# Second-block layer norm: channel mean folded into the expert output weights, their bias and the residual matrix, with the per-step mean subtraction removed

A Trainium2 kernel in raw Bass, reviewed for correctness before it was run.

## The reference

~~~python
import numpy as np
import jax
import jax.numpy as jnp
def _softmax(x, axis=-1):
    return jax.nn.softmax(x, axis=axis)
def _gelu(x):
    return jax.nn.gelu(x, approximate=True)
def _silu(x):
    return jax.nn.silu(x)
def _sigmoid(x):
    return jax.nn.sigmoid(x)
def _layernorm(x, axis=-1, eps=1e-05):
    m = jnp.mean(x, axis=axis, keepdims=True)
    v = jnp.var(x, axis=axis, keepdims=True)
    return (x - m) / jnp.sqrt(v + eps)
def _scatter_add(tgt, idx, src, axis=0):
    return tgt.at[idx].add(src)
def _segment_sum(src, seg, n):
    return jax.ops.segment_sum(src, seg, n)
kernel_name = 'mk_vit_tower_postln_d1_tok_img256_r4_0890c2'
def setup_inputs(seed: int=0):
    np.random.seed(seed)
    _w = jnp.asarray
    def _rec_inputs():
        import jax
        import jax.numpy as jnp
        _rk = jax.random.key(seed)
        x = -0.000125008 + 0.999885 * jax.random.normal(jax.random.fold_in(_rk, 1), (128, 64, 64, 64), jnp.float32)
        return x
    x = _rec_inputs()
    def _L0_tok_setup():
        import jax, jax.numpy as jnp
        import numpy as np
        B, C, H, W = (32, 64, 64, 64)
        STRIDE, HEADS = (4, 8)
        def _ln(x, w, b):
            mu = x.mean(-1, keepdims=True)
            var = ((x - mu) ** 2).mean(-1, keepdims=True)
            return (x - mu) * jax.lax.rsqrt(var + 1e-05) * w + b
        key = jax.random.key(seed)
        ks = jax.random.split(key, 4)
        return {'features': jax.random.normal(ks[0], (B, C, H, W), dtype=jnp.float32), 'ln_q_w': jnp.ones((C,), jnp.float32), 'ln_q_b': jnp.zeros((C,), jnp.float32), 'Wq': jax.random.normal(ks[1], (C, C), dtype=jnp.float32) * 0.02, 'ln_kv_w': jnp.ones((C,), jnp.float32), 'ln_kv_b': jnp.zeros((C,), jnp.float32), 'Wkv': jax.random.normal(ks[2], (2 * C, C), dtype=jnp.float32) * 0.02, 'proj_w': jax.random.normal(ks[3], (C, C), dtype=jnp.float32) * 0.02, 'proj_b': jnp.zeros((C,), jnp.float32), 'conv_stride': STRIDE, 'num_heads': HEADS}
    _L0_tok_all = _L0_tok_setup()
    _L0_tok_in = {k: v for k, v in _L0_tok_all.items() if k in ('ln_q_w', 'ln_q_b', 'Wq', 'ln_kv_w', 'ln_kv_b', 'Wkv', 'proj_w', 'proj_b')}
    del _L0_tok_all
    def _L0_attn_setup():
        import jax, jax.numpy as jnp
        import numpy as np
        import math
        CHUNK = 128
        def _build_slopes(n):
            def p2(n):
                start = 2.0 ** (-2.0 ** (-(math.log2(n) - 3)))
                return [start ** (i + 1) for i in range(n)]
            if math.log2(n).is_integer():
                s = p2(n)
            else:
                c = 2 ** math.floor(math.log2(n))
                s = p2(c) + p2(2 * c)[0::2][:n - c]
            return np.asarray(s, dtype=np.float32)
        def _lightning_attn(q, k, v, slopes):
            b, h, l, d = q.shape
            n = l // CHUNK
            s = slopes.reshape(h, 1, 1)
            pos = jnp.arange(CHUNK, dtype=q.dtype)
            diff = pos[:, None] - pos[None, :]
            mask = jnp.where(diff >= 0, jnp.exp(-s * diff), 0.0)[None]
            q_dec = jnp.exp(-slopes[:, None] * pos)[None, :, :, None]
            k_dec = jnp.exp(-slopes[:, None] * (CHUNK - pos))[None, :, :, None]
            blk = jnp.exp(-slopes * CHUNK).reshape(1, h, 1, 1)
            qc = q.reshape(b, h, n, CHUNK, d).transpose(2, 0, 1, 3, 4)
            kc = k.reshape(b, h, n, CHUNK, d).transpose(2, 0, 1, 3, 4)
            vc = v.reshape(b, h, n, CHUNK, d).transpose(2, 0, 1, 3, 4)
            def step(S, xs):
                qi, ki, vi = xs
                scores = jnp.einsum('bhcd,bhed->bhce', qi, ki) * mask
                intra = jnp.einsum('bhce,bhed->bhcd', scores, vi)
                inter = jnp.einsum('bhcd,bhde->bhce', qi * q_dec, S)
                S_new = blk * S + jnp.einsum('bhcd,bhce->bhde', ki * k_dec, vi)
                return (S_new, intra + inter)
            S0 = jnp.zeros((b, h, d, d), q.dtype)
            _, o = jax.lax.scan(step, S0, (qc, kc, vc))
            return o.transpose(1, 2, 0, 3, 4).reshape(b, h, l, d)
        key = jax.random.key(seed)
        k1, k2, k3 = jax.random.split(key, 3)
        b, l, c, h = (8, 4096, 64, 8)
        x = jax.random.normal(k1, (b, l, c), dtype=jnp.float32)
        w_qkv = jax.random.normal(k2, (c, 3 * c), dtype=jnp.float32) * 0.02
        w_proj = jax.random.normal(k3, (c, c), dtype=jnp.float32) * 0.02
        b_proj = jnp.zeros((c,), dtype=jnp.float32)
        slopes = jnp.asarray(_build_slopes(h))
        return {'x': x, 'w_qkv': w_qkv, 'w_proj': w_proj, 'b_proj': b_proj, 'slopes': slopes}
    _L0_attn_all = _L0_attn_setup()
    _L0_attn_in = {k: v for k, v in _L0_attn_all.items() if k in ('w_qkv', 'w_proj', 'b_proj', 'slopes')}
    del _L0_attn_all
    def _L0_ffn_setup():
        import jax, jax.numpy as jnp
        import numpy as np
        NUM_EXPERTS = 8
        TOP_K = 2
        B, S, D = (8, 2048, 64)
        def _moe(tokens, router_w, w1, b1, w2, b2):
            N = tokens.shape[0]
            E = router_w.shape[0]
            logits = tokens.astype(jnp.float32) @ router_w.astype(jnp.float32).T
            probs = jax.nn.softmax(logits, axis=-1)
            rw, re = jax.lax.top_k(probs, TOP_K)
            if TOP_K > 1:
                rw = rw / jnp.maximum(rw.sum(-1, keepdims=True), 1e-12)
            rw = rw.astype(tokens.dtype)
            combine = jnp.zeros((N, E), tokens.dtype).at[jnp.arange(N)[:, None], re].set(rw)
            out = tokens
            for e in range(E):
                h = jax.nn.gelu(tokens @ w1[e] + b1[e], approximate=False)
                y = h @ w2[e] + b2[e]
                out = out + combine[:, e:e + 1] * y
            return out
        key = jax.random.key(seed)
        ks = jax.random.split(key, 4)
        scale = 1.0 / np.sqrt(D).astype(np.float32)
        return {'input_embeddings': jax.random.normal(ks[0], (B, S, D), jnp.float32), 'router_w': jax.random.normal(ks[1], (NUM_EXPERTS, D), jnp.float32) * scale, 'w1': jax.random.normal(ks[2], (NUM_EXPERTS, D, D), jnp.float32) * scale, 'b1': jnp.zeros((NUM_EXPERTS, D), jnp.float32), 'w2': jax.random.normal(ks[3], (NUM_EXPERTS, D, D), jnp.float32) * scale, 'b2': jnp.zeros((NUM_EXPERTS, D), jnp.float32)}
    _L0_ffn_all = _L0_ffn_setup()
    _L0_ffn_in = {k: v for k, v in _L0_ffn_all.items() if k in ('router_w', 'w1', 'b1', 'w2', 'b2')}
    del _L0_ffn_all
    return {'x': x, 'L0_tok_ln_q_w': _L0_tok_in['ln_q_w'], 'L0_tok_ln_q_b': _L0_tok_in['ln_q_b'], 'L0_tok_Wq': _L0_tok_in['Wq'], 'L0_tok_ln_kv_w': _L0_tok_in['ln_kv_w'], 'L0_tok_ln_kv_b': _L0_tok_in['ln_kv_b'], 'L0_tok_Wkv': _L0_tok_in['Wkv'], 'L0_tok_proj_w': _L0_tok_in['proj_w'], 'L0_tok_proj_b': _L0_tok_in['proj_b'], 'L0_attn_w_qkv': _L0_attn_in['w_qkv'], 'L0_attn_w_proj': _L0_attn_in['w_proj'], 'L0_attn_b_proj': _L0_attn_in['b_proj'], 'L0_attn_slopes': _L0_attn_in['slopes'], 'L0_ffn_router_w': _L0_ffn_in['router_w'], 'L0_ffn_w1': _L0_ffn_in['w1'], 'L0_ffn_b1': _L0_ffn_in['b1'], 'L0_ffn_w2': _L0_ffn_in['w2'], 'L0_ffn_b2': _L0_ffn_in['b2']}
def reference(x, L0_tok_ln_q_w, L0_tok_ln_q_b, L0_tok_Wq, L0_tok_ln_kv_w, L0_tok_ln_kv_b, L0_tok_Wkv, L0_tok_proj_w, L0_tok_proj_b, L0_attn_w_qkv, L0_attn_w_proj, L0_attn_b_proj, L0_attn_slopes, L0_ffn_router_w, L0_ffn_w1, L0_ffn_b1, L0_ffn_w2, L0_ffn_b2):
    import jax
    import jax.numpy as jnp
    def _L0_tok_ref(features, ln_q_w, ln_q_b, Wq, ln_kv_w, ln_kv_b, Wkv, proj_w, proj_b, conv_stride, num_heads):
        import jax, jax.numpy as jnp
        import numpy as np
        B, C, H, W = (32, 64, 64, 64)
        STRIDE, HEADS = (4, 8)
        def _ln(x, w, b):
            mu = x.mean(-1, keepdims=True)
            var = ((x - mu) ** 2).mean(-1, keepdims=True)
            return (x - mu) * jax.lax.rsqrt(var + 1e-05) * w + b
        s = conv_stride
        b, c, hh, ww = features.shape
        h, w = (hh // s, ww // s)
        hw, n, d = (h * w, s * s, c // num_heads)
        scale = c ** (-0.5)
        x = features.reshape(b, c, h, s, w, s)
        reduce_feats = x.mean((3, 5)).reshape(b, c, hw).transpose(0, 2, 1)
        unf = x.transpose(0, 1, 2, 4, 3, 5).reshape(b, c, hw, n).transpose(0, 2, 3, 1)
        q = _ln(reduce_feats, ln_q_w, ln_q_b) @ Wq.T
        q = q.reshape(b, hw, num_heads, d).transpose(0, 2, 1, 3)
        kv = _ln(unf, ln_kv_w, ln_kv_b) @ Wkv.T
        kv = kv.reshape(b, hw, n, 2, num_heads, d).transpose(3, 0, 4, 1, 2, 5)
        k, v = (kv[0], kv[1])
        attn = jax.nn.softmax(jnp.einsum('bhpd,bhpnd->bhpn', q * scale, k), axis=-1)
        aggre = jnp.einsum('bhpn,bhpnd->bhpd', attn, v)
        aggre = aggre.transpose(0, 2, 1, 3).reshape(b, hw, c)
        return reduce_feats + aggre @ proj_w.T + proj_b
    def _L0_attn_ref(x, w_qkv, w_proj, b_proj, slopes):
        import jax, jax.numpy as jnp
        import numpy as np
        import math
        CHUNK = 128
        def _build_slopes(n):
            def p2(n):
                start = 2.0 ** (-2.0 ** (-(math.log2(n) - 3)))
                return [start ** (i + 1) for i in range(n)]
            if math.log2(n).is_integer():
                s = p2(n)
            else:
                c = 2 ** math.floor(math.log2(n))
                s = p2(c) + p2(2 * c)[0::2][:n - c]
            return np.asarray(s, dtype=np.float32)
        def _lightning_attn(q, k, v, slopes):
            b, h, l, d = q.shape
            n = l // CHUNK
            s = slopes.reshape(h, 1, 1)
            pos = jnp.arange(CHUNK, dtype=q.dtype)
            diff = pos[:, None] - pos[None, :]
            mask = jnp.where(diff >= 0, jnp.exp(-s * diff), 0.0)[None]
            q_dec = jnp.exp(-slopes[:, None] * pos)[None, :, :, None]
            k_dec = jnp.exp(-slopes[:, None] * (CHUNK - pos))[None, :, :, None]
            blk = jnp.exp(-slopes * CHUNK).reshape(1, h, 1, 1)
            qc = q.reshape(b, h, n, CHUNK, d).transpose(2, 0, 1, 3, 4)
            kc = k.reshape(b, h, n, CHUNK, d).transpose(2, 0, 1, 3, 4)
            vc = v.reshape(b, h, n, CHUNK, d).transpose(2, 0, 1, 3, 4)
            def step(S, xs):
                qi, ki, vi = xs
                scores = jnp.einsum('bhcd,bhed->bhce', qi, ki) * mask
                intra = jnp.einsum('bhce,bhed->bhcd', scores, vi)
                inter = jnp.einsum('bhcd,bhde->bhce', qi * q_dec, S)
                S_new = blk * S + jnp.einsum('bhcd,bhce->bhde', ki * k_dec, vi)
                return (S_new, intra + inter)
            S0 = jnp.zeros((b, h, d, d), q.dtype)
            _, o = jax.lax.scan(step, S0, (qc, kc, vc))
            return o.transpose(1, 2, 0, 3, 4).reshape(b, h, l, d)
        b, l, c = x.shape
        h = slopes.shape[0]
        d = c // h
        scale = d ** (-0.5)
        qkv = (x @ w_qkv).reshape(b, l, 3, h, d)
        q = qkv[:, :, 0].transpose(0, 2, 1, 3) * scale
        k = qkv[:, :, 1].transpose(0, 2, 1, 3)
        v = qkv[:, :, 2].transpose(0, 2, 1, 3)
        o = _lightning_attn(q, k, v, slopes)
        out = o.transpose(0, 2, 1, 3).reshape(b, l, c) @ w_proj + b_proj
        return out
    def _L0_ffn_ref(input_embeddings, router_w, w1, b1, w2, b2):
        import jax, jax.numpy as jnp
        import numpy as np
        NUM_EXPERTS = 8
        TOP_K = 2
        B, S, D = (8, 2048, 64)
        def _moe(tokens, router_w, w1, b1, w2, b2):
            N = tokens.shape[0]
            E = router_w.shape[0]
            logits = tokens.astype(jnp.float32) @ router_w.astype(jnp.float32).T
            probs = jax.nn.softmax(logits, axis=-1)
            rw, re = jax.lax.top_k(probs, TOP_K)
            if TOP_K > 1:
                rw = rw / jnp.maximum(rw.sum(-1, keepdims=True), 1e-12)
            rw = rw.astype(tokens.dtype)
            combine = jnp.zeros((N, E), tokens.dtype).at[jnp.arange(N)[:, None], re].set(rw)
            out = tokens
            for e in range(E):
                h = jax.nn.gelu(tokens @ w1[e] + b1[e], approximate=False)
                y = h @ w2[e] + b2[e]
                out = out + combine[:, e:e + 1] * y
            return out
        b, s, d = input_embeddings.shape
        tokens = input_embeddings.reshape(b * s, d)
        return _moe(tokens, router_w, w1, b1, w2, b2).reshape(b, s, d)
    h = _L0_tok_ref(x, L0_tok_ln_q_w, L0_tok_ln_q_b, L0_tok_Wq, L0_tok_ln_kv_w, L0_tok_ln_kv_b, L0_tok_Wkv, L0_tok_proj_w, L0_tok_proj_b, 4, 8)
    h = _layernorm(h + _L0_attn_ref(h, L0_attn_w_qkv, L0_attn_w_proj, L0_attn_b_proj, L0_attn_slopes), axis=-1)
    h = _layernorm(h + _L0_ffn_ref(h, L0_ffn_router_w, L0_ffn_w1, L0_ffn_b1, L0_ffn_w2, L0_ffn_b2), axis=-1)
    return h
_drawn_inputs = setup_inputs
def setup_inputs(seed=0):
    import zlib
    import numpy as np
    out = dict(_drawn_inputs(seed))
    spreads = {'L0_tok_ln_q_w': (1.0, 0.6),
     'L0_tok_ln_q_b': (0.0, 2.0),
     'L0_tok_ln_kv_w': (1.0, 0.6),
     'L0_tok_ln_kv_b': (0.0, 0.395),
     'L0_tok_proj_b': (0.0, 0.1),
     'L0_attn_b_proj': (0.0, 0.1),
     'L0_ffn_b1': (0.0, 0.345),
     'L0_ffn_b2': (0.0, 0.1)}
    factors = {'L0_tok_Wq': 26.121, 'L0_attn_w_qkv': 8.0, 'L0_attn_w_proj': 8.0, 'L0_attn_slopes': 8.0}
    for name, (base, spread) in spreads.items():
        noise = np.random.default_rng([zlib.crc32(name.encode()), seed]).standard_normal(out[name].shape)
        drawn = base * np.exp(spread * noise) if base else spread * noise
        out[name] = jnp.asarray(drawn.astype(out[name].dtype))
    for name, factor in factors.items():
        out[name] = (out[name] * factor).astype(out[name].dtype)
    return out
~~~

## The kernel before

This version passed the check below.

Parts that the change does not touch are left out, as marked.

~~~python
from contextlib import ExitStack
import concourse.bass as bass
from concourse import mybir
ALU = mybir.AluOpType
ACT = mybir.ActivationFunctionType
AX = mybir.AxisListType.X
F32 = mybir.dt.float32
F16 = mybir.dt.float16
I32 = mybir.dt.int32
def vit_tower_kernel(nc, x, ln_q_w, ln_q_b, Wq, ln_kv_w, ln_kv_b, Wkv, proj_w, proj_b,
                     w_qkv, w_proj, b_proj, slopes, router_w, w1, b1, w2, b2, out):
    P = 128
    B, C, HH, WW = x.shape
    ST = 4
    N = ST * ST
    PX = HH * WW // 2
    HEADS = slopes.shape[0]
    D = C // HEADS
    E = router_w.shape[0]
    SL = 2 * HEADS
    UNITS = B
    TOK_SCALE = float(C) ** -0.5
    ATT_SCALE = float(D) ** -0.5
    EPS = 1e-5
    WS = 64.0
    GN = 4
    NG = N // GN
    NS = N // 2
# ... lines 29 to 51 left out
            step(i, 0)
            step(i, 1)
        with eng.Fori(4, UNITS // 2 - 1) as i:
            step(i, 0)
            step(i, 1)
        for i in range(UNITS // 2 - 1, UNITS // 2 + 3):
            step(i, 0)
            step(i, 1)
    with ExitStack() as ctx:
        def sb(name, shape, dt=F32):
            return ctx.enter_context(nc.sbuf_tensor(name, shape, dt))
        def sem(name):
            return ctx.enter_context(nc.semaphore(name))
        ps = ctx.enter_context(nc.psum_tensor("ps", [P, 8, 512], F32))
        psf = ps[:].rearrange("p b c -> p (b c)")
        KB = [ps[:, 0, :], ps[:, 1, :]]
        CVB = [ps[:, 2, :], ps[:, 3, :]]
        SCB = [ps[:, 4, :], ps[:, 5, :]]
        B6 = ps[:, 6, :]
        B7 = ps[:, 7, :]
        ident = sb("ident", [P, P])
        ident2 = sb("ident2", [P, P])
        ones = sb("ones", [P, P])
        blockmask = sb("blockmask", [P, P])
        headmask = sb("headmask", [P, SL])
        w_ckv = sb("w_ckv", [P, 3 * P])
        w_h = sb("w_h", [P, 3 * P], F16)
        w_l = sb("w_l", [P, 3 * P], F16)
        w_qc = sb("w_qc", [P, 2 * P])
        w_pj = sb("w_pj", [P, P])
        w_aq = sb("w_aq", [P, P])
        w_avki = sb("w_avki", [P, 3 * P])
        w_ap = sb("w_ap", [P, P])
        bk_row = sb("bk_row", [P, P])
        bq_row = sb("bq_row", [P, P])
        bp_row = sb("bp_row", [P, P])
        bv_col = sb("bv_col", [P, 1])
        pb_col = sb("pb_col", [P, 1])
        decay = sb("decay", [P, HEADS, P])
        kdec = sb("kdec", [P, HEADS])
        qdec = sb("qdec", [P, P])
        h1 = sb("h1", [P, UNITS, P])
        with ExitStack() as early:
            def sb1(name, shape, dt=F32):
                return early.enter_context(nc.sbuf_tensor(name, shape, dt))
# ... lines 97 to 119 left out
            NV = 2 * N + 4
# ... lines 121 to 142 left out
            VW = P + D
# ... lines 144 to 156 left out
            s_set = sem("s_set")
            s_dve0 = sem("s_dve0")
            s_act0 = sem("s_act0")
            s_pe0 = sem("s_pe0")
# ... lines 161 to 205 left out
            LOADS = 24
            block = early.enter_context(nc.Block())
            xr = x.rearrange("n c (s a b) w -> (n c) s a b w", s=2, b=ST)
            def row(ap, n):
                return ap.unsqueeze(0).to_broadcast([P, n])
            @block.sync
            def _(sp):
# ... lines 213 to 222 left out
                for m in range(2):
                    r = slice(64 * m, 64 * m + 64)
                    todo += [
                        (pb_col[r, :], proj_b.unsqueeze(1)),
                        (w_aq[r, 64 * m:64 * m + 64], w_qkv[:, 0:64]),
                        (w_avki[r, 64 * m:64 * m + 64], w_qkv[:, 128:192]),
# ... lines 229 to 241 left out
                with sp.Fori(1, UNITS // 2) as i:
                    load(i, 0)
                    load(i, 1)
            @block.tensor
            def _(pe):
                pe.wait_ge(s_dve0, 1)
                for j in range(4):
                    nc.tensor.transpose(ps[:, 0, j * P:(j + 1) * P], cat[:, j, :], ident[:])
                for j in range(2):
                    nc.tensor.matmul(ps[:, 1, j * P:(j + 1) * P], ones[:], scr[:, j, :], start=True, stop=True)
                pe.wait_ge(s_act0, 1)
                nc.tensor.transpose(ps[:, 1, 2 * P:3 * P], qd_tok[:], ident[:]).then_inc(s_pe0, 1)
                pe.wait_ge(s_dve0, 2)
                def step(i, s):
                    o = 1 - s
# ... lines 257 to 326 left out
                    def aggregated():
                        if there(i, s, 2):
# ... lines 329 to 331 left out
                            if s == 1:
                                pe.wait_ge(st_ev, pairs(i, 0, 2))
                            nc.tensor.transpose(B6[:, 0:P], aggn[:], ident[:]).then_inc(agT_pe, 1)
                    def projected():
                        if there(i, s, 2):
# ... lines 337 to 369 left out
                    if there(i, s, 4):
                        pe.wait_ge(oT_done, done(i, s, 4, 1))
                        nc.tensor.matmul(B7[:, P:2 * P], oT[:], w_ap[:], start=True, stop=True).then_inc(pr_done, 1)
                units(pe, step)
            @block.scalar
            def _(act):
                act.wait_ge(s_dve0, 1)
                for h in range(HEADS):
                    nc.scalar.activation(decay[:, h, :], diff[:], ACT.Exp, scale=nsl[:, h:h + 1])
                nc.scalar.activation(kdec[:], nsl[:], ACT.Exp, scale=pos[:, 1:2])
                nc.scalar.activation(qd_tok[:], scr[:, 2, :], ACT.Exp, scale=pos[:, 0:1]).then_inc(s_act0, 1)
                act.wait_ge(s_dve0, 2)
                def step(i, s):
                    o = 1 - s
                    def squares(src, dst, to=None):
                        return nc.scalar.activation(src if to is None else to, src, ACT.Square, accum_out=dst)
                    def pixels_values(j):
                        if not there(i, s, 0):
# ... lines 388 to 436 left out
                    if there(i, s, -1):
# ... lines 438 to 443 left out
                        ins.then_inc(qp_ev, 1)
                        nc.scalar.activation(h1[:, bass.ds(2 * i + s + 1, 1), :], red[:].unsqueeze(1),
                                             ACT.Copy, scale=1.0 / N).then_inc(rcp_done, 1)
                    pixels_values(3)
# ... lines 448 to 465 left out
            def _(pool):
                for t in (w_aq, w_ap, w_avki, vpad, ident, blockmask):
                    nc.gpsimd.memset(t[:], 0.0).then_inc(s_zero, 1)
                nc.gpsimd.memset(ones[:], 1.0).then_inc(s_zero, 1)
# ... lines 470 to 474 left out
                pool.wait_ge(s_zero, 8)
                link(nc.gpsimd.affine_select(out=ident[:], in_=ident[:], compare_op=ALU.not_equal, fill=1.0, base=0,
                                             pattern=[[-1, P]], channel_multiplier=1))
                for m in range(2):
# ... lines 479 to 482 left out
                def step(i, s):
# ... lines 484 to 500 left out
                    if there(i, s, 3):
                        pool.wait_ge(qk_ev, done(i, s, 3, 2))
                        pool.wait_ge(sc_done, done(i, s, 5, 4))
                        nc.gpsimd.tensor_tensor(
                            qm[:, o, :].rearrange("p (j c) -> p j c", c=P),
                            qT[:, o, :].unsqueeze(1).to_broadcast([P, SL, P]),
                            headmask[:].unsqueeze(2).to_broadcast([P, SL, P]), ALU.mult).then_inc(qm_done, 1)
                        pool.wait_ge(vk_ev, done(i, s, 3, 2))
                        nc.gpsimd.tensor_tensor(htok[:, o, :], htok[:, o, :], bp_row[:],
                                                ALU.add).then_inc(hb_done, 1)
                    if there(i, s, 1):
                        pool.wait_ge(aw_done, done(i, s, 1, 1))
                        pool.wait_ge(agg_done, done(i, s, 2, 1))
                        nc.gpsimd.tensor_tensor(
                            pv[:].rearrange("p (k d) -> p k d", d=D),
                            vs[:, o, :].rearrange("p (k d) -> p k d", d=D),
                            aw[:].unsqueeze(2).to_broadcast([P, N * SL, D]), ALU.mult).then_inc(pv_done, 1)
                units(pool, step)
            @block.vector
            def _(dve):
# ... lines 521 to 523 left out
                V = nc.vector
                link(V.memset(ssq[:], 1.0))
                link(V.tensor_copy(diff[:], diffi[:]))
                link(V.tensor_scalar(tril[:], diff[:], 0.0, None, ALU.is_ge))
                link(V.tensor_scalar(diff[:], diff[:], 0.0, None, ALU.max))
                link(V.tensor_copy(pos[:, 0:1], posi[:]))
                link(V.tensor_scalar(pos[:, 1:2], pos[:, 0:1], -1.0, float(P), ALU.mult, ALU.add))
                link(V.tensor_scalar(nsl[:], slb[:], -1.0, None, ALU.mult))
                for m in range(2):
                    link(V.tensor_copy(scr[:, 2, m * C:(m + 1) * C].rearrange("p (h d) -> p h d", d=D),
                                       nsl[:].unsqueeze(2).to_broadcast([P, HEADS, D])))
                    link(V.tensor_copy(bp_row[:, m * C:(m + 1) * C], bprow64[:]))
                for j, b_at, dst in ((0, 1, col[:, 0:1]), (1, 3, col[:, 1:2]), (2, 3, bv_col[:])):
                    link(V.tensor_tensor(scr[:, 3, 0:C], rows[:, j, :], lnb[:, b_at, :], ALU.mult))
                    link(V.tensor_reduce(dst, scr[:, 3, 0:C], AX, ALU.add))
                for j, g_at in ((0, 0), (1, 2), (2, 2)):
                    link(V.tensor_tensor(rows[:, j, :], rows[:, j, :], lnb[:, g_at, :], ALU.mult))
                    link(V.tensor_reduce(col[:, 2:3], rows[:, j, :], AX, ALU.add))
                    link(V.tensor_scalar(col[:, 3:4], col[:, 2:3], -1.0 / C, None, ALU.mult))
                    link(V.tensor_scalar(rows[:, j, :], rows[:, j, :], col[:, 3:4], None, ALU.add))
                for j in range(4):
                    for m in range(2):
                        link(V.tensor_copy(cat[:, j, m * C:(m + 1) * C], rows[:, j, :]))
                link(V.tensor_scalar(scr[:, 0, :], ident[:], col[:, 0:1], None, ALU.mult))
                link(V.tensor_scalar(scr[:, 1, :], ident[:], col[:, 1:2], None, ALU.mult))
                link(V.scalar_tensor_tensor(w_ckv[:, 0:P], blockmask[:], -1.0 / C, ident[:], ALU.mult, ALU.add))
                link(V.tensor_scalar(w_qc[:, P:2 * P], w_ckv[:, 0:P], 1.0 / N, None, ALU.mult))
                link(V.tensor_copy(w_avki[:, 2 * P:3 * P], w_ckv[:, 0:P]))
                for t in (w_ap, bp_row):
                    th = t[:].rearrange("p (m c) -> p m c", c=C)
                    link(V.tensor_reduce(col[:, 4:6], th, AX, ALU.add))
                    link(V.tensor_scalar(col[:, 6:8], col[:, 4:6], -1.0 / C, None, ALU.mult))
                    link(V.tensor_tensor(th, th, col[:, 6:8].unsqueeze(2).to_broadcast([P, 2, C]), ALU.add))
                V.tensor_scalar(ident2[:], ident[:], 2.0, None, ALU.mult).then_inc(s_dve0, 1)
                dve.wait_ge(s_pe0, 1)
                for j, dst in ((0, w_qc[:, 0:P]), (1, w_ckv[:, 2 * P:3 * P]), (2, w_ckv[:, P:2 * P]), (3, w_pj[:])):
                    link(V.tensor_tensor(dst, ps[:, 0, j * P:(j + 1) * P], blockmask[:], ALU.mult))
                link(V.tensor_scalar(w_qc[:, 0:P], w_qc[:, 0:P], 1.0 / N, None, ALU.mult))
                link(V.tensor_copy(bq_row[:], ps[:, 1, 0:P]))
                link(V.tensor_scalar(bk_row[:], ps[:, 1, P:2 * P], WS, None, ALU.mult))
                link(V.tensor_scalar(w_ckv[:, P:3 * P], w_ckv[:, P:3 * P], WS, None, ALU.mult))
                link(V.tensor_copy(w_h[:], w_ckv[:]))
                link(V.tensor_tensor(w_l[:], w_ckv[:], w_h[:], ALU.subtract))
                link(V.tensor_copy(qdec[:], ps[:, 1, 2 * P:3 * P]))
                V.tensor_tensor(decay[:], decay[:], tril[:].unsqueeze(1).to_broadcast([P, HEADS, P]),
                                ALU.mult).then_inc(s_dve0, 1)
                dve.wait_ge(s_dve0, 2)
                def heads(ap):
                    return ap.rearrange("p (m c) -> p m c", c=C)
                def step(i, s):
                    o = 1 - s
                    def keys(g):
                        if there(i, s, 0):
                            dve.wait_ge(grp, done(i, s, 1, NS, 2 * g + 2))
                            V.tensor_tensor(kq[:, g * GN * P:(g + 1) * GN * P].rearrange("p (n c) -> p n c", c=P),
                                            KB[g % 2].rearrange("p (n c) -> p n c", c=P),
                                            qq[:, s, :].unsqueeze(1).to_broadcast([P, GN, P]),
                                            ALU.mult).then_inc(kq_done, 1)
                    def mask(r):
# ... lines 583 to 592 left out
                    if there(i, s, 1):
                        dve.wait_ge(kq_done, done(i, s, 1, NG))
                        V.tensor_reduce(sc[:], kq[:].rearrange("p (k d) -> p k d", d=D), AX,
                                        ALU.add).then_inc(dred_done, 1)
                    mask(0)
                    if there(i, s, 2):
                        dve.wait_ge(pv_done, done(i, s, 2, 1))
                        V.tensor_reduce(agg[:], pv[:].rearrange("p (n c) -> p c n", c=P), AX,
                                        ALU.add).then_inc(agg_ch, 1)
                    mask(1)
# ... lines 603 to 607 left out
                    if there(i, s, 2):
                        dve.wait_ge(agg_ch, done(i, s, 2, 1))
                        dve.wait_ge(agT_pe, done(i, s, 3, 1))
                        V.tensor_tensor(aggn[:].rearrange("p (j d) -> p j d", d=D),
                                        agg[:].rearrange("p (j d) -> p j d", d=D),
                                        rden[:].unsqueeze(2).to_broadcast([P, SL, D]), ALU.mult).then_inc(agg_done, 1)
                    if there(i, s, 0):
                        dve.wait_ge(dred_done, done(i, s, 1, 1))
# ... lines 616 to 630 left out
                    assert n[0] == 9
                    rs_b = yrs[:, 0:2 * N].unsqueeze(2).to_broadcast([P, 2 * N, HEADS])
                    link_q, nq = chain(dve, q_ch, done(i, s, 0, 3))
                    link, n = chain(dve, soft_ch, done(i, s, 2, 5))
                    if there(i, s, 1):
# ... lines 636 to 639 left out
                        link(V.tensor_tensor(s3, s3, rs_b, ALU.mult))
                        link(V.tensor_tensor(sn, sn, sbias[:, o, :].unsqueeze(1).to_broadcast([P, N, SL]), ALU.add))
                        link(V.tensor_reduce(mx[:], sc[:].rearrange("p (n j) -> p j n", j=SL), AX, ALU.max))
                        V.tensor_tensor(sn, sn, mx[:].unsqueeze(1).to_broadcast([P, N, SL]),
                                        ALU.subtract).then_inc(s3_done, 1)
                    mask(2)
                    keys(1)
                    mask(3)
                    if there(i, s, 3) and s == 1:
                        dve.wait_ge(st_ev, pairs(i, 0, 2))
                        dve.wait_ge(s_pe, pairs(i, -1))
                        V.tensor_tensor(kd[:].rearrange("p (m h d) -> p m h d", m=2, d=D),
                                        kpl[:].rearrange("p (m h d) -> p m h d", m=2, d=D),
                                        kdec[:].unsqueeze(1).unsqueeze(3).to_broadcast([P, 2, HEADS, D]),
                                        ALU.mult).then_inc(kd_done, 1)
                    if there(i, s, 5):
                        V.tensor_tensor(h1[:, bass.ds(2 * i + s - 5, 1), :].rearrange("p u (m c) -> p (u m) c", c=C),
                                        heads(lt[:]), yrs[:, 2 * N:2 * N + 2].unsqueeze(2).to_broadcast([P, 2, C]),
                                        ALU.mult).then_inc(h1_done, 1)
                    if there(i, s, -1):
                        link_q(V.tensor_tensor(heads(q2[:]), heads(qps[:]),
                                               yrs[:, 2 * N + 2:2 * N + 4].unsqueeze(2).to_broadcast([P, 2, C]),
                                               ALU.mult))
                    if there(i, s, 1):
                        dve.wait_ge(ex_done, done(i, s, 1, 1))
                        V.tensor_tensor(aw[:].rearrange("p (k h) -> p k h", h=HEADS),
                                        ex[:].rearrange("p (k h) -> p k h", h=HEADS), rs_b,
                                        ALU.mult).then_inc(aw_done, 1)
                        link(V.tensor_reduce(den[:], ex[:].rearrange("p (n j) -> p j n", j=SL), AX, ALU.add))
                    if there(i, s, -1):
                        link_q(V.tensor_tensor(qq[:, o, :], q2[:], bq_row[:], ALU.add))
                        link_q(V.tensor_tensor(qc[:], qq[:, o, :], bk_row[:], ALU.mult))
                        assert nq[0] == 3
                        V.tensor_reduce(sbias[:, o, :], qc[:].rearrange("p (j d) -> p j d", d=D), AX,
                                        ALU.add).then_inc(qp_done, 1)
                    if there(i, s, 1):
                        link(V.reciprocal(rden[:], den[:]))
                        assert n[0] == 5
                    if there(i, s, 2):
                        dve.wait_ge(pj_done, done(i, s, 2, 1))
                        dve.wait_ge(vk_pe, done(i, s, 4, 1))
                        dve.wait_ge(rcp_done, done(i, s, 2, 1))
                        V.scalar_tensor_tensor(hT[:, s, :].unsqueeze(1), B6[:, P:2 * P].unsqueeze(1), pb_col[:, 0:1],
                                               h1[:, bass.ds(2 * i + s - 2, 1), :],
                                               ALU.add, ALU.add).then_inc(hT_done, 1)
                    keys(2)
                    keys(3)
                    if there(i, s, 4) and s == 0:
                        dve.wait_ge(s_pe, pairs(i, -1))
                        dve.wait_ge(o_done, done(i, s, 5, 1))
                        V.tensor_tensor(sblk[:].rearrange("p (j d) -> p j d", d=D),
                                        B6[:, 3 * P:4 * P].rearrange("p (j d) -> p j d", d=D),
                                        headmask[:].unsqueeze(2).to_broadcast([P, SL, D]),
                                        ALU.mult).then_inc(sb_done, 1)
                    if there(i, s, 4):
# ... lines 695 to 699 left out
        G = UNITS // 4
        with ExitStack() as late:
            def sb2(name, shape, dt=F32):
                return late.enter_context(nc.sbuf_tensor(name, shape, dt))
            w1bd = sb2("w1bd", [P, E, P])
            w2bd = sb2("w2bd", [P, E, P])
            rt = sb2("rt", [P, 2 * E])
            b1c = sb2("b1c", [P, E])
            b2v = sb2("b2v", [P, 4, P])
            lg = sb2("lg", [P, 2 * UNITS, E])
            ra = sb2("ra", [P, 2 * UNITS, E])
            rb = sb2("rb", [P, 2 * UNITS, E])
            comb = sb2("comb", [P, 2 * UNITS, E])
            r1 = sb2("r1", [P, 2 * UNITS])
            r2 = sb2("r2", [P, 2 * UNITS])
            rank = sb2("rank", [P, E])
            st = sb2("st", [P, 2, 4 * P])
            tokT = sb2("tokT", [P, 2, 4 * P])
            cb = sb2("cb", [P, 2, P])
            cbT = sb2("cbT", [P, 2, P])
# ... lines 720 to 722 left out
            y2 = sb2("y2", [P, 4 * P])
            nst = sb2("nst", [P, 8, 8])
            outb = sb2("outb", [P, 2, 4 * P])
            ld2 = sem("ld2")
            z2 = sem("z2")
            st_a = sem("st_a")
            tr_a = sem("tr_a")
            tv_a = sem("tv_a")
            lg_pe = sem("lg_pe")
            lg_done = sem("lg_done")
            rt_ch = sem("rt_ch")
            rt_sub = sem("rt_sub")
            rt_exp = sem("rt_exp")
# ... lines 736 to 764 left out
            block2 = late.enter_context(nc.Block())
            LOADS2 = 16
            @block2.gpsimd
            def _(pool):
                for t in (w1bd, w2bd, rt, b2v, cb):
                    nc.gpsimd.memset(t[:], 0.0).then_inc(z2, 1)
                for e in range(E):
                    nc.gpsimd.memset(rank[:, e:e + 1], float(E - e)).then_inc(z2, 1)
            @block2.sync
            def _(sp):
                sp.wait_ge(z2, 5 + E)
                todo = []
                for m in range(2):
                    r = slice(64 * m, 64 * m + 64)
                    todo += [(w1bd[r, :, r], w1.rearrange("e i o -> i e o")),
                             (w2bd[r, :, r], w2.rearrange("e i o -> i e o")),
                             (rt[r, m * E:(m + 1) * E], router_w.rearrange("e c -> c e")),
                             (b1c[r, :], b1.rearrange("e c -> c e"))]
                    todo += [(b2v[k * 2 * E + m * E:k * 2 * E + (m + 1) * E, k, r], b2) for k in range(4)]
                assert len(todo) == LOADS2
                for dst, src in todo:
                    sp.dma_start(dst, src, allow_slow_non_contiguous=True).then_inc(ld2, 16)
                def store(i, s):
                    sp.wait_ge(y_done, gdone(i, s, 0, 1))
# ... lines 789 to 797 left out
                for s in range(2):
                    sp.wait_ge(out_done[s], G // 2 * 64)
            @block2.tensor
            def _(pe):
                pe.wait_ge(ld2, 16 * LOADS2)
                def logits(i, s):
                    o = 1 - s
                    if gthere(i, s, 0):
                        pe.wait_ge(st_a, gdone(i, s, 0, 1))
                        pe.wait_ge(tv_a, gdone(i, s, 2, 1))
                        for k in range(4):
                            mm = nc.tensor.transpose(ps[:, s, k * P:(k + 1) * P], st[:, s, k * P:(k + 1) * P],
                                                     ident[:])
                        mm.then_inc(tr_a, 1)
                    if gthere(i, s, 1):
                        pe.wait_ge(tv_a, gdone(i, s, 1, 1))
                        pe.wait_ge(lg_done, gdone(i, s, 3, 1))
                        for k in range(4):
                            mm = nc.tensor.matmul(ps[:, 2 + o, k * 2 * E:(k + 1) * 2 * E],
                                                  tokT[:, o, k * P:(k + 1) * P], rt[:], start=True, stop=True)
                        mm.then_inc(lg_pe, 1)
                groups(pe, logits)
                def turn(i, s):
                    pe.wait_ge(st_b, gdone(i, s, 0, 2))
                    pe.wait_ge(tv_b, gdone(i, s, 1, 2))
                    for k in range(4):
                        nc.tensor.transpose(ps[:, 0, k * P:(k + 1) * P], st[:, s, k * P:(k + 1) * P], ident[:])
                    nc.tensor.transpose(ps[:, 1, 0:P], cb[:, s, :], ident[:]).then_inc(tr_b, 1)
                def step(i, s):
                    o = 1 - s
                    if isinstance(i, int) and i == 0 and s == 0:
                        turn(i, s)
                    for e in range(E):
# ... lines 831 to 834 left out
                                turn(i + 1, 0)
                        if gthere(i, s, 0):
                            if e == 0:
                                pe.wait_ge(tv_b, gdone(i, s, 0, 2))
                            pe.wait_ge(gelu_done, floor0(gdone(i, s, 1, E) + e - 1))
                            nc.tensor.matmul(ps[:, 2 + e % 2, :], w1bd[:, e, :], tokT[:, s, :], start=True,
                                             stop=True).then_inc(up_done, 1)
                        if gthere(i, s, 1):
                            k, f = e // 2, e % 2
                            if e == 0:
                                pe.wait_ge(gelu_done, gdone(i, s, 1, E))
                            pe.wait_ge(pr_read, floor0(gdone(i, s, 2, 8) + e - 1))
                            for q in range(4):
                                mm = nc.tensor.matmul(ps[:, 4 + f, q * P:(q + 1) * P],
                                                      hid[:, o, 4 * f + q, k * P:(k + 1) * P],
                                                      w2bd[:, 4 * f + q, :], start=True, stop=True)
                            mm.then_inc(dn_done, 1)
                            if f == 1:
                                pe.wait_ge(x0_read, floor0(gdone(i, s, 2, 4) + k - 1))
                                nc.tensor.matmul(ps[:, 6 + k % 2, 0:P], cbT[:, o, :], b2v[:, k, :],
                                                 start=True, stop=False)
                                nc.tensor.matmul(ps[:, 6 + k % 2, 0:P], tokT[:, o, k * P:(k + 1) * P], ident2[:],
                                                 start=False, stop=True).then_inc(x0_done, 1)
                groups(pe, step)
            @block2.scalar
            def _(act):
                act.wait_ge(z2, 5 + E)
                def logits(i, s):
                    o = 1 - s
                    if gthere(i, s, -1):
                        act.wait_ge(tr_a, gdone(i, s, 1, 1))
                        nc.scalar.activation(st[:, o, :].rearrange("p (k c) -> p k c", c=P),
                                             h1[:, bass.ds(i * 8 + 4 * s + 4, 4), :], ACT.Copy).then_inc(st_a, 1)
                    if gthere(i, s, 0):
                        act.wait_ge(tr_a, gdone(i, s, 0, 1))
                        act.wait_ge(lg_pe, gdone(i, s, 2, 1))
                        nc.scalar.activation(tokT[:, s, :], ps[:, s, :], ACT.Copy).then_inc(tv_a, 1)
                    if gthere(i, s, 1):
                        act.wait_ge(lg_pe, gdone(i, s, 1, 1))
                        nc.scalar.activation(lg[:, bass.ds(i * 16 + 8 * s - 8, 8), :],
                                             ps[:, 2 + o, 0:8 * E].rearrange("p (t e) -> p t e", e=E),
                                             ACT.Copy).then_inc(lg_done, 1)
                nc.scalar.activation(st[:, 0, :].rearrange("p (k c) -> p k c", c=P), h1[:, 0:4, :],
                                     ACT.Copy).then_inc(st_a, 1)
                groups(act, logits)
# ... lines 880 to 889 left out
                def step(i, s):
                    if gthere(i, s, 0):
                        act.wait_ge(tr_b, gdone(i, s, 0, 1))
                        act.wait_ge(x0_done, gdone(i, s, 2, 4))
                        nc.scalar.activation(tokT[:, s, :], ps[:, 0, :], ACT.Copy).then_inc(tv_b, 1)
                        nc.scalar.activation(cbT[:, s, :], ps[:, 1, 0:P], ACT.Copy).then_inc(tv_b, 1)
                        act.wait_ge(dn_done, gdone(i, s, 2, 8))
                        for e in range(E):
                            if e == E // 2 and gthere(i, s, -1):
                                if s == 0:
                                    stage(i, 1)
                                else:
                                    stage(i + 1, 0)
                            act.wait_ge(up_done, floor0(gdone(i, s, 0, E) - E + 1 + e))
                            nc.scalar.activation(hid[:, s, e, :], ps[:, 2 + e % 2, :], ACT.Gelu,
                                                 bias=b1c[:, e:e + 1]).then_inc(gelu_done, 1)
                groups(act, step)
            @block2.vector
            def _(dve):
                V = nc.vector
                dve.wait_ge(z2, 5 + E)
                dve.wait_ge(lg_done, G)
                T = 2 * UNITS
                link, n = chain(dve, rt_ch, 0)
                def over_e(ap):
                    return ap.unsqueeze(2).to_broadcast([P, T, E])
                rank_b = rank[:].unsqueeze(1).to_broadcast([P, T, E])
                link(V.tensor_reduce(r1[:], lg[:], AX, ALU.max))
                V.tensor_tensor(lg[:], lg[:], over_e(r1[:]), ALU.subtract).then_inc(rt_sub, 1)
                dve.wait_ge(rt_exp, 1)
                link(V.tensor_reduce(r1[:], lg[:], AX, ALU.add))
                link(V.reciprocal(r2[:], r1[:]))
                link(V.tensor_tensor(lg[:], lg[:], over_e(r2[:]), ALU.mult))
                def first_largest(src, hot):
                    link(V.tensor_reduce(r1[:], src, AX, ALU.max))
                    link(V.tensor_tensor(hot, src, over_e(r1[:]), ALU.is_equal))
                    link(V.tensor_tensor(hot, hot, rank_b, ALU.mult))
                    link(V.tensor_reduce(r2[:], hot, AX, ALU.max))
                    link(V.tensor_tensor(hot, hot, over_e(r2[:]), ALU.is_equal))
                first_largest(lg[:], ra[:])
                link(V.scalar_tensor_tensor(comb[:], ra[:], -2.0, lg[:], ALU.mult, ALU.add))
                first_largest(comb[:], rb[:])
                link(V.tensor_tensor(ra[:], ra[:], rb[:], ALU.add))
                link(V.tensor_tensor(lg[:], lg[:], ra[:], ALU.mult))
                link(V.tensor_reduce(r1[:], lg[:], AX, ALU.add))
                link(V.tensor_scalar(r1[:], r1[:], 1e-12, None, ALU.max))
                link(V.reciprocal(r2[:], r1[:]))
                V.tensor_tensor(comb[:], lg[:], over_e(r2[:]), ALU.mult).then_inc(comb_done, 1)
                def per_token(ap):
                    return ap.rearrange("p (t c) -> p t c", c=C)
                def step(i, s):
                    o = 1 - s
                    if not gthere(i, s, 1):
                        return
                    YCH = 4 + 5 + 9
                    link, n = chain(dve, y_ch, gdone(i, s, 2, YCH))
                    if isinstance(i, int) and i == 0:
                        dve.wait_ge(comb_done, 1)
                    for k in range(4):
                        for f in range(2):
                            j = 2 * k + f
                            dve.wait_ge(dn_done, floor0(gdone(i, s, 1, 8) - 7 + j))
                            wv = comb[:, bass.ds(i * 16 + 8 * s - 8 + 2 * k, 2), 4 * f:4 * f + 4].rearrange(
                                "p m e -> p e m")
                            ins = V.tensor_tensor(
                                pr[:, 4 * f:4 * f + 4, :].rearrange("p e (m c) -> p e m c", c=C),
                                ps[:, 4 + f, :].rearrange("p (e m c) -> p e m c", e=4, c=C),
                                wv.unsqueeze(3).to_broadcast([P, 4, 2, C]), ALU.mult)
                            ins.then_inc(pr_read, 1)
                        dve.wait_ge(pr_read, floor0(gdone(i, s, 1, 8) - 6 + 2 * k))
                        link(V.tensor_reduce(y[:, k * P:(k + 1) * P], pr[:].rearrange("p e c -> p c e"), AX, ALU.add))
                        dve.wait_ge(x0_done, floor0(gdone(i, s, 1, 4) - 3 + k))
                        ins = V.tensor_tensor(y[:, k * P:(k + 1) * P], ps[:, 6 + k % 2, 0:P],
                                              y[:, k * P:(k + 1) * P], ALU.add)
                        ins.then_inc(x0_read, 1)
                        dve.wait_ge(x0_read, floor0(gdone(i, s, 1, 4) - 3 + k))
                    v, t, yy = nst[:, 2, :], nst[:, 3, :], nst[:, 4, :]
                    link(V.tensor_reduce(nst[:, 0, :], per_token(y[:]), AX, ALU.add))
                    link(V.tensor_scalar(nst[:, 1, :], nst[:, 0, :], -1.0 / C, None, ALU.mult))
                    link(V.tensor_tensor(per_token(y[:]), per_token(y[:]),
                                         nst[:, 1, :].unsqueeze(2).to_broadcast([P, 8, C]), ALU.add))
                    link(V.tensor_tensor(y2[:], y[:], y[:], ALU.mult))
                    link(V.tensor_reduce(nst[:, 0, :], per_token(y2[:]), AX, ALU.add))
                    link(V.tensor_scalar(v, nst[:, 0, :], 64.0 / 9.0 / C, 64.0 / 9.0 * EPS, ALU.mult, ALU.add))
                    link(V.tensor_scalar(yy.bitcast(I32), v.bitcast(I32), -0.5, float(0x5f3759df), ALU.mult, ALU.add))
                    link(V.tensor_tensor(t, yy, yy, ALU.mult))
                    link(V.tensor_tensor(t, t, v, ALU.mult))
                    link(V.scalar_tensor_tensor(t, t, -10.0 / 3.0, t, ALU.add, ALU.mult))
                    link(V.scalar_tensor_tensor(yy, t, 5.0, yy, ALU.add, ALU.mult))
                    link(V.scalar_tensor_tensor(t, yy, -9.0 / 128.0, yy, ALU.mult, ALU.mult))
                    link(V.tensor_tensor(t, t, v, ALU.mult))
                    link(V.scalar_tensor_tensor(yy, t, 1.5, yy, ALU.add, ALU.mult))
                    assert n[0] == YCH, n
                    dve.wait_ge(out_done[o], 64 * out_before(i, s))
                    V.tensor_tensor(per_token(outb[:, o, :]), per_token(y[:]),
                                    yy.unsqueeze(2).to_broadcast([P, 8, C]), ALU.mult).then_inc(y_done, 1)
                def out_before(i, s):
                    return i - 1 if s == 0 else i
                groups(dve, step)
_INS = ['x', 'L0_tok_ln_q_w', 'L0_tok_ln_q_b', 'L0_tok_Wq', 'L0_tok_ln_kv_w', 'L0_tok_ln_kv_b', 'L0_tok_Wkv',
        'L0_tok_proj_w', 'L0_tok_proj_b', 'L0_attn_w_qkv', 'L0_attn_w_proj', 'L0_attn_b_proj', 'L0_attn_slopes',
        'L0_ffn_router_w', 'L0_ffn_w1', 'L0_ffn_b1', 'L0_ffn_w2', 'L0_ffn_b2']
_OUTS = [((128, 256, 64), 'float32')]
def kernel(**inputs):
# ... lines 994 to 999 left out
    for name in _INS:
        a = _np.ascontiguousarray(inputs[name])
        arrays[f"in_{name}_dram"] = a
        args.append(nc.dram_tensor(f"in_{name}_dram", a.shape, _mybir.dt.from_np(a.dtype), kind="ExternalInput").ap())
    for i, (shape, dtype) in enumerate(_OUTS):
        dt = _mybir.dt.from_np(_np.dtype(dtype))
        args.append(nc.dram_tensor(f"out_{i}_dram", shape, dt, kind="ExternalOutput").ap())
# ... lines 1007 to 1010 left out
~~~

## The change

The last layer norm subtracts the channel mean of twice the token plus the weighted expert outputs, and that operation is linear over channels. The change centres `w2bd` and `b2v` once on VectorE before routing starts, and replaces the doubled identity by `centre2`, twice the block centring matrix already held in `w_ckv[:, 0:P]`. Each group's `y` then arrives with zero mean, so three VectorE instructions per step disappear and `YCH` falls from 18 to 15. TensorE waits for the six set-up links on `rt_ch` before it first reads the centred weights.

~~~diff
--- before.py
+++ after.py
@@ -69,9 +69,9 @@
         SCB = [ps[:, 4, :], ps[:, 5, :]]
         B6 = ps[:, 6, :]
         B7 = ps[:, 7, :]
         ident = sb("ident", [P, P])
-        ident2 = sb("ident2", [P, P])
+        centre2 = sb("centre2", [P, P])
         ones = sb("ones", [P, P])
         blockmask = sb("blockmask", [P, P])
         headmask = sb("headmask", [P, SL])
         w_ckv = sb("w_ckv", [P, 3 * P])
@@ -553,9 +553,9 @@
                     th = t[:].rearrange("p (m c) -> p m c", c=C)
                     link(V.tensor_reduce(col[:, 4:6], th, AX, ALU.add))
                     link(V.tensor_scalar(col[:, 6:8], col[:, 4:6], -1.0 / C, None, ALU.mult))
                     link(V.tensor_tensor(th, th, col[:, 6:8].unsqueeze(2).to_broadcast([P, 2, C]), ALU.add))
-                V.tensor_scalar(ident2[:], ident[:], 2.0, None, ALU.mult).then_inc(s_dve0, 1)
+                V.tensor_scalar(centre2[:], w_ckv[:, 0:P], 2.0, None, ALU.mult).then_inc(s_dve0, 1)
                 dve.wait_ge(s_pe0, 1)
                 for j, dst in ((0, w_qc[:, 0:P]), (1, w_ckv[:, 2 * P:3 * P]), (2, w_ckv[:, P:2 * P]), (3, w_pj[:])):
                     link(V.tensor_tensor(dst, ps[:, 0, j * P:(j + 1) * P], blockmask[:], ALU.mult))
                 link(V.tensor_scalar(w_qc[:, 0:P], w_qc[:, 0:P], 1.0 / N, None, ALU.mult))
@@ -852,10 +852,11 @@
                             if f == 1:
                                 pe.wait_ge(x0_read, floor0(gdone(i, s, 2, 4) + k - 1))
                                 nc.tensor.matmul(ps[:, 6 + k % 2, 0:P], cbT[:, o, :], b2v[:, k, :],
                                                  start=True, stop=False)
-                                nc.tensor.matmul(ps[:, 6 + k % 2, 0:P], tokT[:, o, k * P:(k + 1) * P], ident2[:],
+                                nc.tensor.matmul(ps[:, 6 + k % 2, 0:P], tokT[:, o, k * P:(k + 1) * P], centre2[:],
                                                  start=False, stop=True).then_inc(x0_done, 1)
+                pe.wait_ge(rt_ch, 6)
                 groups(pe, step)
             @block2.scalar
             def _(act):
                 act.wait_ge(z2, 5 + E)
@@ -907,11 +908,17 @@
             @block2.vector
             def _(dve):
                 V = nc.vector
                 dve.wait_ge(z2, 5 + E)
-                dve.wait_ge(lg_done, G)
+                dve.wait_ge(ld2, 16 * LOADS2)
                 T = 2 * UNITS
                 link, n = chain(dve, rt_ch, 0)
+                for t, w in ((w2bd, 2 * E), (b2v, 2 * 4)):
+                    th = t[:].rearrange("p e (m c) -> p (e m) c", c=C)
+                    link(V.tensor_reduce(r1[:, 0:w], th, AX, ALU.add))
+                    link(V.tensor_scalar(r2[:, 0:w], r1[:, 0:w], -1.0 / C, None, ALU.mult))
+                    link(V.tensor_tensor(th, th, r2[:, 0:w].unsqueeze(2).to_broadcast([P, w, C]), ALU.add))
+                dve.wait_ge(lg_done, G)
                 def over_e(ap):
                     return ap.unsqueeze(2).to_broadcast([P, T, E])
                 rank_b = rank[:].unsqueeze(1).to_broadcast([P, T, E])
                 link(V.tensor_reduce(r1[:], lg[:], AX, ALU.max))
@@ -940,9 +947,9 @@
                 def step(i, s):
                     o = 1 - s
                     if not gthere(i, s, 1):
                         return
-                    YCH = 4 + 5 + 9
+                    YCH = 4 + 2 + 9
                     link, n = chain(dve, y_ch, gdone(i, s, 2, YCH))
                     if isinstance(i, int) and i == 0:
                         dve.wait_ge(comb_done, 1)
                     for k in range(4):
@@ -963,12 +970,8 @@
                                               y[:, k * P:(k + 1) * P], ALU.add)
                         ins.then_inc(x0_read, 1)
                         dve.wait_ge(x0_read, floor0(gdone(i, s, 1, 4) - 3 + k))
                     v, t, yy = nst[:, 2, :], nst[:, 3, :], nst[:, 4, :]
-                    link(V.tensor_reduce(nst[:, 0, :], per_token(y[:]), AX, ALU.add))
-                    link(V.tensor_scalar(nst[:, 1, :], nst[:, 0, :], -1.0 / C, None, ALU.mult))
-                    link(V.tensor_tensor(per_token(y[:]), per_token(y[:]),
-                                         nst[:, 1, :].unsqueeze(2).to_broadcast([P, 8, C]), ALU.add))
                     link(V.tensor_tensor(y2[:], y[:], y[:], ALU.mult))
                     link(V.tensor_reduce(nst[:, 0, :], per_token(y2[:]), AX, ALU.add))
                     link(V.tensor_scalar(v, nst[:, 0, :], 64.0 / 9.0 / C, 64.0 / 9.0 * EPS, ALU.mult, ALU.add))
                     link(V.tensor_scalar(yy.bitcast(I32), v.bitcast(I32), -0.5, float(0x5f3759df), ALU.mult, ALU.add))
~~~

## The check

The check is the build for the chip, then a run in the instruction-level simulator with its race detector on. The run must end, and the outputs must be finite and agree with the reference within bounds. The ways it can end:

A. it passes
B. a data race: two accesses to the same memory (SBUF, PSUM or DRAM) that nothing orders, a PSUM bank conflict among them
C. a semaphore race: a wait that different increments can meet, or an increment or clear that is not ordered with a wait and can change what the wait sees
D. deadlock or hang: instructions wait on each other for ever, whether the build finds the cycle, the simulator stops, or the run times out
E. NaN or inf turns up in an output or on the way
F. wrong values: finite, but they differ from the reference by more than the check allows
G. a read of memory that was never written or still holds another tile's data, or an access out of bounds
H. the build refuses the kernel: no space, an operand or instruction that the hardware rules do not allow, or a check of the builder such as low-precision accumulation
I. the chip stops the program with an error

## The review, before the run

**Algebra.** The output before the norm is 2h + Σ comb·(hid·w2 + b2). `comb` is one number per token, half and expert, broadcast over C by `wv.unsqueeze(3).to_broadcast([P, 4, 2, C])`, so centring commutes with it. `tokT` slices are [(m c), token], so `tokT.T @ centre2` is 2(h − mean h) per 64-channel half. `centre2` takes its source from `blockmask * (-1/C) + ident`, which is symmetric. Its entries 1.96875 and −0.03125 are exact in fp32.

**Weights.** `w2bd` is [P, 8, 128], and `"p e (m c) -> p (e m) c"` gives 16 runs of 64, matching `w = 2 * E`. `b2v` gives 8, matching `2 * 4`. The sums run over output columns inside one half. Off-diagonal halves hold memset zeros, sum to 0 and stay 0. `r1` and `r2` are 256 wide, so `0:w` fits. The same rearrange, reduce and broadcast forms already occur for `h1` and `w_ap`.

**w2bd and b2v, the new hazard.** Pool memsets them (z2), DMA fills them (ld2), VectorE now rewrites them, and TensorE reads them.
- VectorE waits for `z2` at 13 and for the full `ld2`, 16·16 = 256, before its first reduce.
- Two passes of three links make six `rt_ch` increments. The third ends `w2bd` and the sixth ends `b2v`.
- TensorE's `pe.wait_ge(rt_ch, 6)` stands before `groups(pe, step)`, the only place where either tensor is a matmul operand.
- `rt_ch` is raised only by VectorE, one link at a time. Later increments only overshoot a monotone `>=` wait, so no other set of increments can meet 6 early.

**Deadlock.** The six links need only Pool memsets and SP loads. TensorE's logits pass needs `ld2`, `st_a`, `tv_a` and `lg_done`, none of which depends on the centring. VectorE then waits for `lg_done` at G = 32, as before. No cycle appears.

**centre2.** `w_ckv[:, 0:P]` is written through a link well before `centre2` reads it. Later writes touch only `w_ckv[:, P:3 * P]`, and `dve.wait_ge(s_pe0, 1)` comes first. The first `s_dve0` increment still sits on this instruction. `centre2` has the size and lifetime of `ident2`.

**y_ch.** The links in a step are four reductions over k, then the square and its reduce, then nine for the variance and inverse root: 15 = 4 + 2 + 9. The base `gdone(i, s, 2, YCH)` and the assertion use the same constant.

**y after the removal.** The square now directly follows the four PSUM additions. The wait at k = 3 is `x0_read >= gdone(i, s, 1, 4) - 3 + 3`, the full count including this step's fourth addition. Quarters 0 to 2 were waited on in turn, so `V.tensor_tensor(y2[:], y[:], y[:], ALU.mult)` is ordered after every write. The last reader of `y` is still the `outb` product, so reuse in the next step is as before.

**Scratch.** `r1` and `r2` are reused by routing only after their linked readers. `nst[:, 1, :]` is no longer read, so no unwritten bytes are consumed.

**PSUM.** The bias matmul still opens the accumulation and the residual closes it in the same bank, guarded by `x0_read`.

**Hardware rules.** All operands are fp32 SBUF starting at partition 0. There is no narrow PSUM write and no mixed-quadrant pair.

**Numerics.** The mean is now removed only to fp32 rounding of the weights and sums, a residue near 1e-7 to 1e-6 against values of order one. Variance from the square of `y` is unaffected at that level.

**Least trust.** The VectorE → TensorE handoff through `rt_ch`. It relies on `chain` incrementing and waiting once per link, which its other uses in the kernel agree with. A leftover `ident2` in unshown lines would break the build, but its shown use was this residual alone.

Chances: A 93%, B 2%, C 1%, D 1%, E 0.5%, F 1.5%, G 0.5%, H 0.5%, I 0%.
Forecast: A.

## The result

The version passed the check.

## Which parts matter

Each of these was run through the same check:

- the change without its part at lines 911 to 914 (from `dve.wait_ge(lg_done, G)`) of the kernel before: gave wrong values ("output 0 (128, 256, 64): relative error 2.889e-02 (under 2e-2 is asked for); farthest at (84, 109, 45): 2.3985180854797363 for 2.5459351539611816")

## Why

The change moves the mean subtraction of the last norm from `y` to the three things that make up `y`. It holds if all three are centred and each is centred before TensorE reads it.

**The values.** `comb` holds one number per token and expert, spread over channels by `wv.unsqueeze(3).to_broadcast([P, 4, 2, C])`, so centring over channels passes through it. `centre2` is twice `w_ckv[:, 0:P]`, which was built as `blockmask` times `-1.0 / C` plus `ident`. That gives 2 − 2/64 on the diagonal and −2/64 elsewhere within each 64-channel half. In the code shown, later writes to that tensor touch only `w_ckv[:, P:3 * P]`.

The run with a part left out decides that the expert half is needed. Without the centring loop, and without the `ld2` wait that was left out with it, the residual is still centred by `centre2`, and the step still skips its own mean subtraction. The expert terms then keep their channel mean, and the run gave wrong values with relative error 2.889e-02, where under 2e-2 is asked for.

**`w2bd` and `b2v`.** Pool clears them, SP's loads fill them, VectorE rewrites them and TensorE reads them. VectorE first waits for `z2` at 13 and for `ld2` at 16·16 = 256. The second wait is new and matters because the loop now stands before `dve.wait_ge(lg_done, G)`. In the old code that wait covered the loads indirectly, through TensorE's own `ld2` wait. Without the new line nothing in the code shown would order the loads before the centring (not run).

**The handoff.** The loop makes two passes of three links, so `rt_ch` reaches 3 when `w2bd` is done and 6 when `b2v` is done. `pe.wait_ge(rt_ch, 6)` stands before `groups(pe, step)`, where both tensors are used. A wait at 5 would leave the last write of `b2v` uncovered by this semaphore, and a wait at 2 would also leave that of `w2bd` (not run).

The wait counts increments and does not name them. In the run without the loop, the routing links raised `rt_ch` past 6. That run ended with wrong values, not with a hang.

**The step's chain.** The links are four reductions over `k`, then the square and its reduce, then nine more: 15, which equals `4 + 2 + 9`. `assert n[0] == YCH, n` compares the two at build. Leaving the 5 would have failed that assertion (not run). The square now reads `y` right after the four additions. The `x0_read` wait after the last of them equals the full count `gdone(i, s, 1, 4)`.

**No cycle.** The six links need only `z2` and `ld2`, and neither depends on TensorE.

**Not settled.** No run removes the `ld2` wait or the `rt_ch` wait alone. TensorE also waits on `st_b`, whose producer is in lines left out, so the `rt_ch` wait may duplicate another order. No run leaves only `b2v` uncentred, and the small margin of the failing run means the check might not notice that.

## On a chip

No chip run is shown. The Trainium skill's page "VectorE: DVE Perf Modes" says a dependent read by the next VectorE instruction can be stale without a semaphore between them. The reduce, scale and add of the centring loop therefore rest on `chain` waiting after every link, and its body is among the lines left out.

## The review in hindsight

The review was right. The deciding step was following `w2bd` and `b2v` from Pool through SP and VectorE to TensorE with numbers: 13, 256, then 3 and 6 on `rt_ch`, against a wait placed before the only matmuls shown that read either tensor. The count of 15 links and the algebra for `comb` closed the other main risks, and the pass agrees with the algebra, while the run without the centring loop shows that the expert terms need the centring.

It named the `rt_ch` handoff as the place of least trust and said that it relied on `chain`, whose body is left out. That was the right reservation.

One gap remains. Its numerics paragraph estimated the rounding residue but never asked how large an uncentred term would be against the bound. The run without the loop misses a 2e-2 limit at 2.889e-02, so a partly missing centring could lie inside the tolerance.

## What to carry to other kernels

When a subtraction is folded into weights ahead of time, list every term that feeds the result and see that each one is transformed; the run that left the expert weights and bias uncentred failed on values, and only by a modest margin. When set-up work moves ahead of an existing wait, check which earlier orders that wait supplied indirectly, such as the arrival of loads, and look for a direct wait in its place. A wait on a shared counter says how many increments came; which ones they are follows from the order in which they are raised: here the routing links satisfied it when the set-up was absent.
